# A change to a kernel

A Trainium2 kernel in Tile for eight cores. Each change is traced through the code before it is run; then its result is given, and at the end why.

## The inputs

From the reference program:

~~~python
kernel_name = 'mk_flamingo_gated_d1_seqx_r8_b4b61e'
~~~

The reference program's inputs, by name, type and shape, before any split over the cores:

~~~text
x: bfloat16 [16, 128, 128]
ctx_2048: bfloat16 [16, 128, 256]
mask_BxS2_fk1: bfloat16 [16, 128]
g_xattn: bfloat16 [1]
g_ffn: bfloat16 [1]
L0_xattn_W_src: bfloat16 [256, 256]
L0_xattn_b_src: bfloat16 [256]
L0_xattn_W_tgt: bfloat16 [128, 128]
L0_xattn_b_tgt: bfloat16 [128]
L0_xattn_W_out: bfloat16 [128, 256]
L0_xattn_b_out: bfloat16 [128]
L0_ffn_w1: bfloat16 [8, 352, 128]
L0_ffn_w2: bfloat16 [8, 128, 352]
L0_ffn_w3: bfloat16 [8, 352, 128]
L0_ffn_new_w1: bfloat16 [1, 352, 128]
L0_ffn_new_w2: bfloat16 [1, 128, 352]
L0_ffn_new_w3: bfloat16 [1, 352, 128]
L0_ffn_gate_weight: bfloat16 [8, 128]
L0_ffn_new_gate_weight: bfloat16 [1, 128]
L0_ffn_gate_bias: bfloat16 [1]
~~~

## The kernel

This version passes the check below.

~~~python
import concourse.bass as bass
import concourse.tile as tile
from concourse import mybir
BF = mybir.dt.bfloat16
F32 = mybir.dt.float32
F32R = mybir.dt.float32r
ALU = mybir.AluOpType
ACTF = mybir.ActivationFunctionType
AX = mybir.AxisListType
NEG = -1.0e30
def input_shard_spec():
    s = ("core_a", "core_b", "hbm")
    return {
        "x": (s, None, None),
        "ctx_2048": (s, None, None),
        "mask_BxS2_fk1": (s, None),
    }
class InOrder:
    def __init__(self, tc, eng):
        self.tc, self.eng = tc, eng
    def __getattr__(self, name):
        f = getattr(self.eng, name)
        def call(*a, **k):
            ins = f(*a, **k)
            self.tc.keep_in_program_order(ins)
            return ins
        return call
def kernel(tc, ins, outs):
    nc = tc.nc
    out = outs[0][:]
    ins = {k: v[tuple(slice(None) for _ in v.shape)] for k, v in ins.items()}
    NE, HID = 9, 352
    HO = (0, 128, HID - 128)
    POOL, SP = nc.gpsimd, nc.sync
    PE, DVE, ACT = InOrder(tc, nc.tensor), InOrder(tc, nc.vector), InOrder(tc, nc.scalar)
    BS = [slice(0, 128), slice(128, 256)]
    with (
        tc.sbuf_pool(name="c", bufs=1) as cp,
        tc.sbuf_pool(name="hs", bufs=8) as hp,
        tc.psum_pool(name="px", bufs=1) as px,
        tc.psum_pool(name="ps", bufs=2) as pp,
        nc.allow_non_contiguous_dma(reason="small"),
    ):
        T = lambda shape, dt, name: cp.tile(shape, dt, name=name)
        P = lambda shape, dt, name: pp.tile(shape, dt, name=name, tag="b")
        two = lambda shape, dt, name: [T(shape, dt, f"{name}{b}") for b in range(2)]
        ACT.preload_act_table_set('natural_log_exp_and_others')
        x_sb = T([128, 2, 128], BF, "x_sb")
        SP.dma_start(out=x_sb[:], in_=ins["x"].rearrange("b t d -> t b d"))
        Ws = T([128, 2, 256], BF, "Ws")
        nc.scalar.dma_start(out=Ws[:], in_=ins["L0_xattn_W_src"].rearrange("(c o) f -> o c f", c=2))
        cn = T([128, 2, 256], BF, "cn")
        SP.dma_start(out=cn[:], in_=ins["ctx_2048"].rearrange("b s f -> s b f"))
        mrow = T([128, 256], BF, "mrow")
        nc.scalar.dma_start(out=mrow[:], in_=ins["mask_BxS2_fk1"].rearrange("b s -> (b s)").partition_broadcast(128))
        Wt = T([128, 128], BF, "Wt")
        SP.dma_start(out=Wt[:], in_=ins["L0_xattn_W_tgt"])
        gg = two([128, 1], BF, "gg")
        for k, nm in enumerate(("g_xattn", "g_ffn")):
            nc.scalar.dma_start(out=gg[k][:], in_=ins[nm].partition_broadcast(128))
        Wo = T([128, 256], BF, "Wo")
        nc.scalar.dma_start(out=Wo[:], in_=ins["L0_xattn_W_out"])
        w1T = T([128, 8, HID], BF, "w1T")
        w3T = T([128, 8, HID], BF, "w3T")
        w2T = T([128, 3, 8, 128], BF, "w2T")
        for wT, nm in ((w1T, "L0_ffn_w1"), (w3T, "L0_ffn_w3")):
            SP.dma_start_transpose(out=wT[:].rearrange("p e h -> p (e h)").unsqueeze(1),
                                   in_=ins[nm].rearrange("e h d -> (e h) d"))
        w2f = ins["L0_ffn_w2"].rearrange("e d h -> (e d) h")
        SP.dma_start_transpose(out=w2T[:, 0:2].rearrange("p c e d -> p c (e d)"), in_=w2f[:, 0:256])
        SP.dma_start_transpose(out=w2T[:, 2:3].rearrange("p c e d -> p c (e d)"), in_=w2f[:, HO[2]:HID])
        rows = T([1, 512], BF, "rows")
        gb = T([1, 16], BF, "gb")
        bmask = T([128, 8], F32, "bmask")
        ident = T([128, 128], BF, "ident")
        gates = T([16, 128], BF, "gates")
        POOL.memset(ident[:], 1.0)
        POOL.affine_select(out=ident[:], in_=ident[:], pattern=[[1, 128]], base=0,
                           channel_multiplier=-1, compare_op=ALU.is_equal, fill=0.0)
        POOL.dma_start(out=rows[:, 256:384], in_=ins["L0_xattn_b_tgt"].unsqueeze(0))
        POOL.dma_start(out=rows[:, 0:256], in_=ins["L0_xattn_b_src"].unsqueeze(0))
        POOL.memset(bmask[:], 1.0)
        POOL.affine_select(out=bmask[:], in_=bmask[:], pattern=[[-16, 8]], base=0,
                           channel_multiplier=1, compare_op=ALU.is_ge, fill=0.0)
        POOL.affine_select(out=bmask[:], in_=bmask[:], pattern=[[16, 8]], base=15,
                           channel_multiplier=-1, compare_op=ALU.is_ge, fill=0.0)
        POOL.dma_start(out=rows[:, 384:512], in_=ins["L0_xattn_b_out"].unsqueeze(0))
        DVE.memset(gates[:], 0.0)
        POOL.dma_start(out=gates[0:8, :], in_=ins["L0_ffn_gate_weight"])
        POOL.dma_start(out=gates[8:9, :], in_=ins["L0_ffn_new_gate_weight"])
        DVE.memset(gb[:], 0.0)
        POOL.dma_start(out=gb[:, 8:9], in_=ins["L0_ffn_gate_bias"].unsqueeze(0))
        nat = {}
        for nm in ("w1", "w3"):
            nat[nm] = T([128, 3, 128], BF, "n" + nm)
            src = ins["L0_ffn_new_" + nm].rearrange("e h d -> (e h) d")
            POOL.dma_start(out=nat[nm][:, 0:2, :], in_=src[0:256].rearrange("(c p) d -> p c d", c=2))
            POOL.dma_start(out=nat[nm][:, 2, :], in_=src[HO[2]:HID])
        nat["w2"] = T([128, HID], BF, "nw2")
        POOL.dma_start(out=nat["w2"][:], in_=ins["L0_ffn_new_w2"].rearrange("e d h -> (e d) h"))
        POOL.memset(w2T[0:32, 2, :, :], 0.0)
        warm = T([128, 512], BF, "warm")
        DVE.memset(warm[:], 0.0)
        onesp = T([128, 128], BF, "onesp")
        DVE.memset(onesp[:], 1.0)
        ones = onesp[0:1, :]
        onesf = T([1, 128], F32, "onesf")
        DVE.memset(onesf[:], 1.0)
        ebase = T([128, 2], F32, "ebase")
        DVE.memset(ebase[:], 0.36787944117144233)
        mhalf = T([128, 1], F32, "mhalf")
        DVE.memset(mhalf[:], -0.5)
        epsc = T([128, 1], F32, "epsc")
        DVE.memset(epsc[:], 1e-5)
        vaug = two([128, 8, 17], BF, "vaug")
        DVE.memset(vaug[0][:], 1.0)
        DVE.memset(vaug[1][:], 1.0)
        identf = T([128, 128], F32, "identf")
        DVE.tensor_copy(identf[:], ident[:])
        negrow = T([128, 256], BF, "negrow")
        negcol = T([128, 2], F32, "negcol")
        mcolf = T([128, 2], F32, "mcolf")
        emask = T([128, 2], F32, "emask")
        tg = two([128, 1], F32, "tg")
        xn = two([128, 128], F32, "xn")
        xnT = two([128, 128], F32, "xnT")
        qT = two([128, 128], F32R, "qT")
        K2 = two([128, 2, 128], F32R, "K2")
        negmax = two([128, 8], BF, "negmax")
        pT = two([128, 8, 128], BF, "pT")
        uT = two([128, 128], F32, "uT")
        cw = two([128, NE], F32, "cw")
        x1nT = two([128, 128], BF, "x1nT")
        x1nTf = two([128, 128], F32, "x1nTf")
        gateT = T([128, 16], F32, "gateT")
        WsT = T([128, 2, 256], BF, "WsT")
        ctxT = two([128, 256], BF, "ctxT")
        WtT = T([128, 128], F32, "WtT")
        WoT = T([128, 2, 128], F32, "WoT")
        bo = T([1, 128], F32, "bo")
        newT = {}
        att = [px.tile([128, 512], F32, name=f"att{j}") for j in range(4)]
        x1w = [px.tile([128, 512], F32, name=f"x1_{b}") for b in range(2)]
        x1 = [t[:, 0:128] for t in x1w]
        def spin(n, w=512):
            for _ in range(n):
                PE.matmul(x1w[1][:, 0:w], warm[:, 0:128], warm[:, 0:w], start=True, stop=True)
        mvs = {}
        def ln1_stats(b):
            st = T([128, 6], F32, f"st{b}")
            DVE.bn_stats(st[:], x_sb[:, b, :])
            mv = T([128, 2], F32, f"mv{b}")
            DVE.bn_aggr(mv[:], st[:])
            rs = T([128, 1], F32, f"rs{b}")
            ACT.activation(rs[:], mv[:, 1:2], ACTF.Ln, bias=epsc[:])
            ACT.activation(rs[:], rs[:], ACTF.Exp, scale=-0.5)
            mvs[b] = (mv, rs)
        def ln1_apply(b):
            mv, rs = mvs[b]
            DVE.tensor_scalar(xn[b][:], x_sb[:, b, :], mv[:, 0:1], rs[:], ALU.subtract, ALU.mult)
        def xnt(b):
            xps = P([128, 128], F32, "xps")
            PE.transpose(xps[:], xn[b][:], identf[:])
            DVE.tensor_copy(xnT[b][:], xps[:])
        def qproj(b):
            qps = P([128, 128], F32, "qps")
            PE.matmul(qps[:], rows[:, 256:384], ones, start=True, stop=False)
            PE.matmul(qps[:], WtT[:], xnT[b][:], start=False, stop=True)
            DVE.tensor_tensor(qT[b][:], qps[:], mrow[:, BS[b]], ALU.mult)
        def mask_row(b, j):
            PE.matmul(att[j][:, 0:256].rearrange("p (a s) -> p a s", a=2), onesp[32 * j:32 * j + 1, :],
                      negrow[32 * j:32 * j + 1, BS[b]].unsqueeze(1).to_broadcast([1, 2, 128]),
                      start=True, stop=False, skip_group_check=True)
        def raw(b, j):
            r = slice(32 * j, 32 * j + 32)
            PE.matmul(att[j][:, 0:256].rearrange("p (a s) -> p a s", a=2), qT[b][r, :], K2[b][r, :, :],
                      start=False, stop=True, skip_group_check=True)
            for a in range(2):
                PE.matmul(att[j][:, 256 + a * 128:384 + a * 128], K2[b][r, a, :], qT[b][r, :],
                          start=False, stop=False, skip_group_check=True)
        def rowmax(b, j):
            DVE.tensor_reduce(negmax[b][:, 2 * j:2 * j + 2], att[j][:, 0:256].rearrange("p (a s) -> p a s", a=2),
                              AX.X, ALU.max, negate=True)
        def sub_exp(b, j):
            for a in range(2):
                h = 2 * j + a
                PE.matmul(att[j][:, 256 + a * 128:384 + a * 128],
                          negmax[b][:, h:h + 1].to_broadcast([128, 128]), ident[:],
                          start=False, stop=True, skip_group_check=True)
            ACT.activation(pT[b][:, 2 * j:2 * j + 2, :].rearrange("p a t -> p (a t)"),
                           att[j][:, 256:512], ACTF.Exp, bias=negcol[:, b:b + 1], scale=0.25)
        avs = {}
        def weigh(b, j):
            if j == 0:
                avs[b] = P([128, 8, 17], F32, "av")
            for h in (2 * j, 2 * j + 1):
                PE.matmul(avs[b][:, h, :], pT[b][:, h, :], vaug[b][:, h, :], start=True, stop=True)
        def resid(b):
            PE.matmul(x1[b], ident[:], x_sb[:, b, :], start=True, stop=False, skip_group_check=True)
            PE.matmul(x1[b], onesf[:], bo[:], start=False, stop=False, skip_group_check=True)
            PE.matmul(x1[b], xnT[b][:], WoT[:, 0, :], start=False, stop=False, skip_group_check=True)
        upd = two([128, 8, 16], F32, "upd")
        def normalize(b):
            rz = T([128, 8], F32, f"rz{b}")
            DVE.reciprocal(rz[:], avs[b][:, :, 16])
            DVE.tensor_tensor(upd[b][:], avs[b][:, :, 0:16], rz[:].unsqueeze(2).to_broadcast([128, 8, 16]), ALU.mult)
        def upd_turn(b):
            ups = P([128, 128], F32, "ups")
            PE.transpose(ups[:], upd[b][:].rearrange("p h j -> p (h j)"), identf[:])
            DVE.tensor_copy(uT[b][:], ups[:])
        def upd_out(b):
            PE.matmul(x1[b], uT[b][:], WoT[:, 1, :], start=False, stop=True, skip_group_check=True)
        def ln2_stats(b):
            st = T([128, 6], F32, f"st2{b}")
            DVE.bn_stats(st[:], x1[b])
            mv = T([128, 2], F32, f"mv2{b}")
            DVE.bn_aggr(mv[:], st[:])
            ve = T([128, 1], F32, f"ve{b}")
            DVE.tensor_scalar(ve[:], mv[:, 1:2], 1e-5, None, ALU.add)
            rs = T([128, 1], F32, f"rs2{b}")
            POOL.tensor_tensor(rs[:], ve[:], mhalf[:], ALU.pow)
            mvs[b] = (mv, rs)
        def ln2_apply(b):
            mv, rs = mvs[b]
            x1n = T([128, 128], F32, f"x1n{b}")
            DVE.tensor_scalar(x1n[:], x1[b], mv[:, 0:1], rs[:], ALU.subtract, ALU.mult)
            nps = P([128, 128], F32, "nps")
            PE.transpose(nps[:], x1n[:], identf[:])
            DVE.tensor_copy(x1nT[b][:], nps[:])
            ACT.activation(x1nTf[b][:], nps[:], ACTF.Copy)
        def route(b):
            lps = P([128, 16], F32, "lps")
            PE.matmul(lps[:, 0:NE], ones, gb[:, 0:NE], start=True, stop=False)
            PE.matmul(lps[:, 0:NE], x1nTf[b][:], gateT[:, 0:NE], start=False, stop=True)
            yield
            lg = T([128, NE], F32, f"lg{b}")
            DVE.tensor_copy(lg[:], lps[:, 0:NE])
            m8 = T([128, 8], F32, f"m8{b}")
            DVE.max(m8[:], lg[:])
            en = T([128, 2], F32, f"en{b}")
            pw = POOL.tensor_tensor(en[:], ebase[:], m8[:, 0:2], ALU.pow)
            if b == 1:
                tc.hold_ready_signals([list(range(8))], behind=pw.ins)
            yield
            i12 = T([128, 2, NE], F32, f"i12{b}")
            for k in range(2):
                DVE.tensor_scalar(i12[:, k, :], lg[:], m8[:, k:k + 1], None, ALU.is_ge)
            yield
            a = T([128, 3], F32, f"a{b}")
            DVE.tensor_scalar(a[:, 0:2], en[:], 1.0, 3.0e35, ALU.add, ALU.min)
            yield
            t = T([128, 1], F32, f"t{b}")
            DVE.scalar_tensor_tensor(t[:], a[:, 0:1], 1e-20, a[:, 1:2], ALU.mult, ALU.mult)
            DVE.tensor_tensor(a[:, 2:3], a[:, 1:2], a[:, 0:1], ALU.subtract)
            yield
            den = T([128, 1], F32, f"den{b}")
            DVE.scalar_tensor_tensor(den[:], a[:, 0:1], a[:, 1:2], t[:], ALU.add, ALU.add)
            yield
            r = T([128, 1], F32, f"r{b}")
            DVE.reciprocal(r[:], den[:])
            yield
            wk = T([128, 3], F32, f"wk{b}")
            DVE.tensor_scalar(wk[:], a[:], r[:], tg[1][:], ALU.mult, ALU.mult)
            yield
            DVE.tensor_scalar(i12[:, 1, :], i12[:, 1, :], wk[:, 0:1], None, ALU.mult)
            yield
            DVE.scalar_tensor_tensor(cw[b][:], i12[:, 0, :], wk[:, 2:3], i12[:, 1, :], ALU.mult, ALU.add)
            ready.add(b)
        ready = set()
        def new_weight(nm):
            nps = P([128, 3, 128], BF, "n" + nm + "p")
            for c in range(3):
                src = nat[nm][:, c, :] if nm != "w2" else nat[nm][:, HO[c]:HO[c] + 128]
                PE.transpose(nps[:, c, :], src, ident[:])
            newT[nm] = T([128, 3, 128], BF, "T" + nm)
            ACT.activation(newT[nm][:], nps[:], ACTF.Copy)
            if nm == "w2":
                POOL.memset(newT["w2"][0:32, 2, :], 0.0)
        live = {}
        def hidden(i):
            b, e = divmod(i, NE)
            h1, h3 = (att[2 * (i % 2) + k][:, 0:384].rearrange("p (c t) -> p c t", c=3) for k in range(2))
            for wT, nm, hps in ((w1T, "w1", h1), (w3T, "w3", h3)):
                for c in range(3):
                    w = wT[:, e, HO[c]:HO[c] + 128] if e < 8 else newT[nm][:, c, :]
                    PE.matmul(hps[:, c, :], w, x1nT[b][:], start=True, stop=True)
            live[i] = (h1, h3)
        def gate(i):
            h1, h3 = live[i]
            sl = hp.tile([128, 3, 128], BF, name="sl")
            ACT.activation(sl[:], h1, ACTF.Silu)
            H = hp.tile([128, 3, 128], BF, name="H")
            DVE.tensor_tensor(H[:], sl[:], h3, ALU.mult)
            live[i] = H
        def down(i):
            b, e = divmod(i, NE)
            H = live.pop(i)
            y = P([128, 128], F32, "y")
            for c in range(3):
                w = w2T[:, c, e, :] if e < 8 else newT["w2"][:, c, :]
                PE.matmul(y[:], H[:, c, :], w, start=(c == 0), stop=(c == 2))
            ys = hp.tile([128, 128], BF, name="ys")
            ACT.activation(ys[:], y[:], ACTF.Copy, scale=cw[b][:, e:e + 1])
            live[i] = ys
        def acc(i):
            b, e = divmod(i, NE)
            PE.matmul(x1[b], ident[:], live.pop(i)[:], start=False, stop=True, skip_group_check=True)
        def turn(ps, src):
            tp = ps.bitcast(BF)[:, 0:512].rearrange("p (c s) -> p c s", c=2)
            for c in range(2):
                for r in range(2):
                    PE.transpose(tp[:, c, r * 128:(r + 1) * 128], src[:, r, c * 128:(c + 1) * 128], ident[:])
            return tp
        def keys(b):
            for a in range(2):
                DVE.scalar_tensor_tensor(K2[b][:, a, :], kps[:, BS[b]], emask[:, a:a + 1], mrow[:, BS[b]],
                                         ALU.mult, ALU.mult)
        def tanh(k):
            ACT.activation(tg[k][:], gg[k][:], ACTF.Exp, scale=2.0)
            yield
            DVE.tensor_scalar(tg[k][:], tg[k][:], 1.0, None, ALU.add)
            yield
            DVE.reciprocal(tg[k][:], tg[k][:])
            yield
            DVE.tensor_scalar(tg[k][:], tg[k][:], -2.0, 1.0, ALU.mult, ALU.add)
            yield
        spin(5)
        ln1_stats(0)
        ln1_stats(1)
        ln1_apply(0)
        tp = turn(att[0][:], Ws)
        ACT.activation(WsT[:], tp, ACTF.Copy)
        wps = att[2][:].bitcast(BF)[:, 0:128]
        PE.transpose(wps, Wt[:], ident[:])
        ACT.activation(WtT[:], wps, ACTF.Copy)
        DVE.tensor_scalar(negrow[:], mrow[:], 0.0, NEG, ALU.is_equal, ALU.mult)
        xnt(0)
        tp = turn(att[1][:], cn)
        ACT.activation(ctxT[0][:], tp[:, 0, :], ACTF.Copy)
        DVE.tensor_copy(ctxT[1][:], tp[:, 1, :])
        mps = x1w[0][:, 0:2]
        for b in range(2):
            PE.matmul(mps[:, b:b + 1], mrow[0:1, BS[b]], ones[:, 0:1], start=True, stop=True)
        spin(1)
        qproj(0)
        kpt = P([128, 256], F32, "kps")
        kps = kpt[:]
        PE.matmul(kps, rows[:, 0:128], ones[:, 0:1].to_broadcast([1, 256]), start=True, stop=False)
        for c in range(2):
            PE.matmul(kps, WsT[:, c, 0:128], ctxT[c][:], start=False, stop=(c == 1))
        DVE.tensor_reduce(emask[:], bmask[:].rearrange("p (j a) -> p a j", a=2), AX.X, ALU.add)
        for j in range(4):
            mask_row(0, j)
        keys(0)
        vps = P([128, 2, 128], F32, "vps")
        for b in range(2):
            PE.matmul(vps[:, b, :], ones, rows[:, 128:256], start=True, stop=False)
            for c in range(2):
                PE.matmul(vps[:, b, :], ctxT[c][:, BS[b]], WsT[:, c, 128:256], start=False, stop=(c == 1))
        t0 = tanh(0)
        next(t0)
        DVE.tensor_copy(mcolf[:], mps)
        next(t0)
        for b in range(2):
            ACT.activation(vaug[b][:, :, 0:16], vps[:, b, :].rearrange("p (h j) -> p h j", h=8),
                           ACTF.Copy, scale=mcolf[:, b:b + 1])
        for j in range(4):
            raw(0, j)
        DVE.tensor_scalar(negcol[:], mcolf[:], 0.0, NEG, ALU.is_equal, ALU.mult)
        next(t0)
        ln1_apply(1)
        next(t0)
        rowmax(0, 0)
        wo_ps = x1w[0][:, 128:256].bitcast(BF).rearrange("p (c o) -> p c o", c=2)
        for c in range(2):
            PE.transpose(wo_ps[:, c, :], Wo[:, c * 128:(c + 1) * 128], ident[:])
        ACT.activation(WoT[:], wo_ps, ACTF.Copy, scale=tg[0][:])
        rowmax(0, 1)
        sub_exp(0, 0)
        keys(1)
        xnt(1)
        rowmax(0, 2)
        sub_exp(0, 1)
        rowmax(0, 3)
        sub_exp(0, 2)
        DVE.tensor_scalar(bo[:], rows[:, 384:512], tg[0][0:1, :], None, ALU.mult)
        qproj(1)
        sub_exp(0, 3)
        resid(0)
        for j in range(4):
            weigh(0, j)
        normalize(0)
        for j in range(4):
            mask_row(1, j)
        for j in range(4):
            raw(1, j)
        rowmax(1, 0)
        upd_turn(0)
        sub_exp(1, 0)
        rowmax(1, 1)
        upd_out(0)
        sub_exp(1, 1)
        rowmax(1, 2)
        ln2_stats(0)
        rowmax(1, 3)
        sub_exp(1, 2)
        sub_exp(1, 3)
        t1 = tanh(1)
        next(t1)
        ACT.preload_act_table_set('silu_and_others')
        resid(1)
        ln2_apply(0)
        for j in range(4):
            weigh(1, j)
        normalize(1)
        upd_turn(1)
        gps = P([128, 16], BF, "gps")
        PE.transpose(gps[:], gates[:], ident[0:16, 0:16])
        DVE.tensor_copy(gateT[:], gps[:])
        yo = two([128, 128], BF, "yo")
        N = 2 * NE
        def side():
            upd_out(1)
            next(t1)
            r0 = route(0)
            next(r0)
            next(t1)
            next(r0)
            yield
            ln2_stats(1)
            next(t1)
            next(r0)
            yield
            next(r0)
            next(r0)
            yield
            for _ in r0:
                yield
                next(r0, None)
            ln2_apply(1)
            yield
            r1 = route(1)
            next(r1)
            next(r1)
            yield
            next(r1)
            for _ in r1:
                yield
                next(r1, None)
        sd = side()
        pend, accs = [], []
        hidden(0)
        for i in range(N + 8):
            if i + 1 < N:
                hidden(i + 1)
            if i < N:
                gate(i)
            next(sd, None)
            if i in (4, 5, 6):
                new_weight(("w1", "w3", "w2")[i - 4])
            for _ in range(2 if len(pend) > 1 else 1):
                if pend and pend[0] // NE in ready:
                    k = pend.pop(0)
                    down(k)
                    accs.append(k)
            if i < N:
                pend.append(i)
            while len(accs) > (1 if i < N else 0):
                k = accs.pop(0)
                acc(k)
                if k == NE - 1:
                    DVE.tensor_copy(yo[0][:], x1[0])
            if not pend and not accs and i >= N:
                break
        DVE.tensor_copy(yo[1][:], x1[1])
        every = T([128, 8, 2, 128], BF, "every")
        with tc.collective(replica_groups=[list(range(8))], shared_outs=[every[:]], sems=1) as cc:
            (recv,) = cc.sems
            inc = 0
            for b in range(2):
                inc += cc.remote_dma_broadcast_einops(every[:, :, b, :], yo[b][:], remote_sem=recv,
                                                      repeat="R p f -> S p R f")
            cc.wait_inc(recv, inc, acquire=[every[:]])
        SP.dma_start(out=out.rearrange("(r b) t d -> t (r b) d", b=2),
                     in_=every[:].rearrange("p r b d -> p (r b) d"))
~~~

## The check

Each version is built for the chip and then run in the instruction-level simulator with its race detector on. The run must end, and the outputs must be finite and agree with the reference within bounds. A version can fail by a data race, a semaphore race, a deadlock, NaN or inf, wrong values, a read of memory that it has not written, or a refusal by the build. The simulator fills memory that was never written with NaN and refuses most reads of bytes that still belong to an earlier tile. Tile gives a tile its slot at its first write; tiles of one tag take their slots in the order in which the code first writes them, while other ready work may be reordered; a deadlock over slots is found when the kernel is built.

## Change 1, to the kernel above

~~~diff
--- before.py
+++ after.py
@@ -230,13 +230,13 @@
             ACT.activation(x1nTf[b][:], nps[:], ACTF.Copy)
         def route(b):
             lps = P([128, 16], F32, "lps")
-            PE.matmul(lps[:, 0:NE], ones, gb[:, 0:NE], start=True, stop=False)
-            PE.matmul(lps[:, 0:NE], x1nTf[b][:], gateT[:, 0:NE], start=False, stop=True)
+            nc.tensor.matmul(lps[:, 0:NE], ones, gb[:, 0:NE], start=True, stop=False)
+            nc.tensor.matmul(lps[:, 0:NE], x1nTf[b][:], gateT[:, 0:NE], start=False, stop=True)
             yield
             lg = T([128, NE], F32, f"lg{b}")
-            DVE.tensor_copy(lg[:], lps[:, 0:NE])
+            nc.vector.tensor_copy(lg[:], lps[:, 0:NE])
             m8 = T([128, 8], F32, f"m8{b}")
-            DVE.max(m8[:], lg[:])
+            nc.vector.max(m8[:], lg[:])
             en = T([128, 2], F32, f"en{b}")
             pw = POOL.tensor_tensor(en[:], ebase[:], m8[:, 0:2], ALU.pow)
             if b == 1:
@@ -244,36 +244,36 @@
             yield
             i12 = T([128, 2, NE], F32, f"i12{b}")
             for k in range(2):
-                DVE.tensor_scalar(i12[:, k, :], lg[:], m8[:, k:k + 1], None, ALU.is_ge)
+                nc.vector.tensor_scalar(i12[:, k, :], lg[:], m8[:, k:k + 1], None, ALU.is_ge)
             yield
             a = T([128, 3], F32, f"a{b}")
-            DVE.tensor_scalar(a[:, 0:2], en[:], 1.0, 3.0e35, ALU.add, ALU.min)
+            nc.vector.tensor_scalar(a[:, 0:2], en[:], 1.0, 3.0e35, ALU.add, ALU.min)
             yield
             t = T([128, 1], F32, f"t{b}")
-            DVE.scalar_tensor_tensor(t[:], a[:, 0:1], 1e-20, a[:, 1:2], ALU.mult, ALU.mult)
-            DVE.tensor_tensor(a[:, 2:3], a[:, 1:2], a[:, 0:1], ALU.subtract)
+            nc.vector.scalar_tensor_tensor(t[:], a[:, 0:1], 1e-20, a[:, 1:2], ALU.mult, ALU.mult)
+            nc.vector.tensor_tensor(a[:, 2:3], a[:, 1:2], a[:, 0:1], ALU.subtract)
             yield
             den = T([128, 1], F32, f"den{b}")
-            DVE.scalar_tensor_tensor(den[:], a[:, 0:1], a[:, 1:2], t[:], ALU.add, ALU.add)
+            nc.vector.scalar_tensor_tensor(den[:], a[:, 0:1], a[:, 1:2], t[:], ALU.add, ALU.add)
             yield
             r = T([128, 1], F32, f"r{b}")
-            DVE.reciprocal(r[:], den[:])
+            nc.vector.reciprocal(r[:], den[:])
             yield
             wk = T([128, 3], F32, f"wk{b}")
-            DVE.tensor_scalar(wk[:], a[:], r[:], tg[1][:], ALU.mult, ALU.mult)
-            yield
-            DVE.tensor_scalar(i12[:, 1, :], i12[:, 1, :], wk[:, 0:1], None, ALU.mult)
-            yield
-            DVE.scalar_tensor_tensor(cw[b][:], i12[:, 0, :], wk[:, 2:3], i12[:, 1, :], ALU.mult, ALU.add)
+            nc.vector.tensor_scalar(wk[:], a[:], r[:], tg[1][:], ALU.mult, ALU.mult)
+            yield
+            nc.vector.tensor_scalar(i12[:, 1, :], i12[:, 1, :], wk[:, 0:1], None, ALU.mult)
+            yield
+            nc.vector.scalar_tensor_tensor(cw[b][:], i12[:, 0, :], wk[:, 2:3], i12[:, 1, :], ALU.mult, ALU.add)
             ready.add(b)
         ready = set()
         def new_weight(nm):
             nps = P([128, 3, 128], BF, "n" + nm + "p")
             for c in range(3):
                 src = nat[nm][:, c, :] if nm != "w2" else nat[nm][:, HO[c]:HO[c] + 128]
-                PE.transpose(nps[:, c, :], src, ident[:])
+                nc.tensor.transpose(nps[:, c, :], src, ident[:])
             newT[nm] = T([128, 3, 128], BF, "T" + nm)
-            ACT.activation(newT[nm][:], nps[:], ACTF.Copy)
+            nc.scalar.activation(newT[nm][:], nps[:], ACTF.Copy)
             if nm == "w2":
                 POOL.memset(newT["w2"][0:32, 2, :], 0.0)
         live = {}
@@ -283,14 +283,14 @@
             for wT, nm, hps in ((w1T, "w1", h1), (w3T, "w3", h3)):
                 for c in range(3):
                     w = wT[:, e, HO[c]:HO[c] + 128] if e < 8 else newT[nm][:, c, :]
-                    PE.matmul(hps[:, c, :], w, x1nT[b][:], start=True, stop=True)
+                    nc.tensor.matmul(hps[:, c, :], w, x1nT[b][:], start=True, stop=True)
             live[i] = (h1, h3)
         def gate(i):
             h1, h3 = live[i]
             sl = hp.tile([128, 3, 128], BF, name="sl")
-            ACT.activation(sl[:], h1, ACTF.Silu)
+            nc.scalar.activation(sl[:], h1, ACTF.Silu)
             H = hp.tile([128, 3, 128], BF, name="H")
-            DVE.tensor_tensor(H[:], sl[:], h3, ALU.mult)
+            nc.vector.tensor_tensor(H[:], sl[:], h3, ALU.mult)
             live[i] = H
         def down(i):
             b, e = divmod(i, NE)
@@ -298,13 +298,13 @@
             y = P([128, 128], F32, "y")
             for c in range(3):
                 w = w2T[:, c, e, :] if e < 8 else newT["w2"][:, c, :]
-                PE.matmul(y[:], H[:, c, :], w, start=(c == 0), stop=(c == 2))
+                nc.tensor.matmul(y[:], H[:, c, :], w, start=(c == 0), stop=(c == 2))
             ys = hp.tile([128, 128], BF, name="ys")
-            ACT.activation(ys[:], y[:], ACTF.Copy, scale=cw[b][:, e:e + 1])
+            nc.scalar.activation(ys[:], y[:], ACTF.Copy, scale=cw[b][:, e:e + 1])
             live[i] = ys
         def acc(i):
             b, e = divmod(i, NE)
-            PE.matmul(x1[b], ident[:], live.pop(i)[:], start=False, stop=True, skip_group_check=True)
+            nc.tensor.matmul(x1[b], ident[:], live.pop(i)[:], start=False, stop=True, skip_group_check=True)
         def turn(ps, src):
             tp = ps.bitcast(BF)[:, 0:512].rearrange("p (c s) -> p c s", c=2)
             for c in range(2):
@@ -447,39 +447,36 @@
             for _ in r1:
                 yield
                 next(r1, None)
-        sd = side()
-        pend, accs = [], []
-        hidden(0)
-        for i in range(N + 8):
-            if i + 1 < N:
-                hidden(i + 1)
-            if i < N:
-                gate(i)
-            next(sd, None)
-            if i in (4, 5, 6):
-                new_weight(("w1", "w3", "w2")[i - 4])
-            for _ in range(2 if len(pend) > 1 else 1):
-                if pend and pend[0] // NE in ready:
-                    k = pend.pop(0)
-                    down(k)
-                    accs.append(k)
-            if i < N:
-                pend.append(i)
-            while len(accs) > (1 if i < N else 0):
-                k = accs.pop(0)
-                acc(k)
-                if k == NE - 1:
-                    DVE.tensor_copy(yo[0][:], x1[0])
-            if not pend and not accs and i >= N:
-                break
-        DVE.tensor_copy(yo[1][:], x1[1])
-        every = T([128, 8, 2, 128], BF, "every")
-        with tc.collective(replica_groups=[list(range(8))], shared_outs=[every[:]], sems=1) as cc:
-            (recv,) = cc.sems
-            inc = 0
-            for b in range(2):
-                inc += cc.remote_dma_broadcast_einops(every[:, :, b, :], yo[b][:], remote_sem=recv,
-                                                      repeat="R p f -> S p R f")
-            cc.wait_inc(recv, inc, acquire=[every[:]])
-        SP.dma_start(out=out.rearrange("(r b) t d -> t (r b) d", b=2),
-                     in_=every[:].rearrange("p r b d -> p (r b) d"))
+        n_sem = 2
+        evs = [T([128, 8, 128], BF, f"every{b}") for b in range(2)]
+        with tc.collective(replica_groups=[list(range(8))], shared_outs=[e[:] for e in evs], sems=2) as cc:
+            def send(b):
+                nc.vector.tensor_copy(yo[b][:], x1[b])
+                inc = cc.remote_dma_broadcast_einops(evs[b][:], yo[b][:], remote_sem=cc.sems[b],
+                                                     repeat="R p f -> S p R f")
+                cc.wait_inc(cc.sems[b], inc, acquire=[evs[b][:]])
+                SP.dma_start(out=out.rearrange("(r b) t d -> b t r d", b=2)[b], in_=evs[b][:])
+            upd_out(1)
+            next(t1)
+            for _ in route(0):
+                next(t1, None)
+            ln2_stats(1)
+            ln2_apply(1)
+            hidden(0)
+            for i in range(N + 2):
+                if i + 1 < N:
+                    hidden(i + 1)
+                if i < N:
+                    gate(i)
+                if i == 2:
+                    for _ in route(1):
+                        pass
+                if i in (4, 5, 6):
+                    new_weight(("w1", "w3", "w2")[i - 4])
+                if 1 <= i <= N:
+                    down(i - 1)
+                if i >= 2:
+                    acc(i - 2)
+                    if i - 2 == NE - 1:
+                        send(0)
+            send(1)
~~~

### Trace

1. The diff, in order.
 - `route`: the `PE.`/`DVE.` calls become `nc.tensor`/`nc.vector`; it touches `lps` (tag "b"), `lg`, `m8`, `i12`, `a`, `t`, `den`, `r`, `wk` and `cw`. `tc.hold_ready_signals` stays.
 - `new_weight`, `hidden`, `gate`, `down`, `acc`: the same replacement; they touch `att[0..3]`, `x1`, tag "b", and tags `sl`, `H`, `ys`.
 - The main loop: the `sd` generator is no longer driven. `route(0)`, `ln2_stats(1)` and `ln2_apply(1)` run before `hidden(0)`, and `route(1)` runs at i == 2.
 - The exchange: `every` [128,8,2,128] becomes `evs`, two tiles [128,8,128]. One semaphore becomes two. The whole loop moves inside `tc.collective`, and `send(b)` copies, broadcasts, waits and stores.

2. Loss of `keep_in_program_order`. Can a reordered instruction break an accumulation? `lps` is written with `start=True`, then `start=False`, on the same columns of one tile, so the second depends on the first by its write. `y` has three matmuls on one region, chained likewise. `acc` adds to `x1[b]` with `start=False`; two `acc` calls may swap with no harm to the sum beyond rounding. Each must follow `upd_out(b)`, which writes the same columns, and the `ln2_stats`/`ln2_apply` reads of `x1[b]`, by tracked accesses. These orders come from the tiles, not from the wrapper.

3. `hidden` in the bank of `att`. Each matmul is `start=True, stop=True` on its own 128 columns. The Trainium skill's PSUM page says such a start clears the written-bits of the whole bank and leaves the data. No partial sum is open in those banks: the attention sums in `att` were read by `sub_exp(1, j)` before, and `hidden(0)` must wait for those readers. Values stay intact under any order of c.

4. Bank conflicts. `hidden(i+2)` writes the banks that `gate(i)` reads: for i = 0, `att[0]` and `att[1]`, read by Silu and by the multiply. Those readers are traced before `hidden(2)`, which comes at trip i = 1, so a write-after-read edge exists. `gate(0)` Silu reads `att[0]` while the multiply reads `att[1]`, different banks. `x1[0]` and `x1[1]` are separate tiles, hence separate banks. No unordered pair is found.

5. Slots of tag "b", two of them. From the change on, the first writes in code order are: `lps`(0), `nps`(1), y0 at i=1, `lps`(1) and y1 at i=2, y2 at i=3, `nw1p` and y3 at i=4, `nw3p` and y4, `nw2p` and y5, then y6 to y17. Does any tile need a later one before its release? `lps`(0) is freed by the copy to `lg`; `nps` by two copies; `y` by the copy to `ys`, which needs `cw[b]`. `cw[0]` is complete before y0. `cw[1]` is first needed by y9 at i=10, and `route(1)` finished at i=2. No cycle is formed.

6. Slots in `hp`, eight per tag. On trip i, `gate(i)` makes `H` i, `down(i-1)` consumes `H` i-1, and `acc(i-2)` consumes `ys` i-2. At most about two are live, well under eight.

7. Loop by hand. i=0: `hidden(1)`, `gate(0)`. i=1: `hidden(2)`, `gate(1)`, `down(0)`. i=2: `hidden(3)`, `gate(2)`, `route(1)`, `down(1)`, `acc(0)`. i=7: `hidden(8)` reads `newT["w1"]` and `newT["w3"]`, made at i=4 and 5. i=9: `down(8)` reads `newT["w2"]`, made at i=6, its memset included. i=10: `acc(8)`, then `send(0)`. i=18: `down(17)`, `acc(16)`. i=19: `acc(17)`. Then `send(1)`. `live` moves from H to ys for each index before `acc` pops it. All 18 are covered once.

8. `tg[1]`. `next(t1)` ran once earlier (Exp). Now one `next` adds 1; the first yield of `route(0)` runs the reciprocal, the second the final multiply-add. `wk` is traced after the seventh yield. Both `wk` reads therefore follow the finished gate. The read stands.

9. Tables. A plain Silu may move relative to the in-order Exps. `gate(0)` needs `x1nT[0]`, whose transpose on PE follows `sub_exp(1, 3)`'s matmuls. The Trainium skill's ScalarE page says the back end puts a load before an activation that needs one. The cost is time at worst.

10. Exchange shapes. `evs[b][:]` is [128,8,128], as was `every[:, :, b, :]`. `out.rearrange(... -> b t r d)[b]` is [128,8,128], matching the store's source. Bytes per partition: 2 × 8 × 128 × 2 = 4096, equal to `every`. `yo[b]` is bf16, written by DVE from fp32 PSUM. The store reads `evs[b]` only after `acquire=[evs[b][:]]`.

11. Semaphores. Can an increment of the second broadcast meet the first wait? `send(0)` uses `cc.sems[0]`, `send(1)` uses `cc.sems[1]`, and each wait uses its own `inc`. A fast peer's second broadcast raises only semaphore 1. No shared count remains.

12. Deadlock between cores. Wait 0 on a core needs the eight first broadcasts; each depends on b=0 work plus earlier tracing, and none on any core's second broadcast. Wait 1 needs the second broadcasts, which may sit behind wait 0. The chain runs forward on all cores, with no return edge.

13. `hold_ready_signals` is now called within an open collective, in `route(1)`. Is it refused, or does it hold signals that `pw` needs? `pw` reads `ebase` and `m8[1]`, which need no peer, so holding behind it closes no cycle. If the signals were placed at entry, the tiles `evs` have no earlier user, so an early signal exposes nothing. Whether the builder objects to the call there is decided by lines not printed.

14. Weighing. Reordering, slots, shapes and counts all close. The riskiest new access is the remote write into `evs[0]` while the loop still runs; `cc.wait_inc(cc.sems[b], inc, acquire=[evs[b][:]])` with its own semaphore closes it. What remains is the builder's treatment of the late hold and of compute inside the collective. The forecast is a pass, with moderate confidence.

Verdict before the run: it passes the check (chance of passing: 64 in 100).

### Result

The version passed the check.

## Why change 1 passed

A near version read memory that it had not written, or went out of bounds:

~~~text
concourse.bass_interp.WorkerFailure: Worker process crashed during simulation: 1 (exit code 1), 2 (exit code 1), 3 (exit code 1), 4 (exit code 1), 5 (exit code 1), 6 (exit code 1), 7 (exit code 1), 8 (exit code 1)
Worker 1 raised RuntimeError: Attempt to read data for sbuf tensor cw0_195 (id: 54) accessed memory that's uninitialized
(The other workers' errors are in this exception's `raised`, and on stderr.)
~~~

From that version to this one (the hunks that bear on the fault; 3 others are left out):

~~~diff
--- before.py
+++ after.py
@@ -457,7 +457,11 @@
                 cc.wait_inc(cc.sems[b], inc, acquire=[evs[b][:]])
                 SP.dma_start(out=out.rearrange("(r b) t d -> b t r d", b=2)[b], in_=evs[b][:])
-            sd = side()
+            upd_out(1)
+            next(t1)
+            for _ in route(0):
+                next(t1, None)
+            ln2_stats(1)
+            ln2_apply(1)
             hidden(0)
-            lag = 3
             for i in range(N + 2):
                 if i + 1 < N:
@@ -465,10 +469,9 @@
                 if i < N:
                     gate(i)
-                next(sd, None)
+                if i == 2:
+                    for _ in route(1):
+                        pass
                 if i in (4, 5, 6):
                     new_weight(("w1", "w3", "w2")[i - 4])
-                if i == NE + 2:
-                    for k in range(NE):
-                        pass
                 if 1 <= i <= N:
                     down(i - 1)
~~~

The likeliest place to break is the read of the routing weights: `down` scales by `cw[b][:, e:e + 1]`, and the loop now calls `down(i - 1)` from i = 1 with no `ready` test. The original loop had `if pend and pend[0] // NE in ready`, which held `down` back until `route` had traced its last line.

In this version `for _ in route(0):` runs to the end before `hidden(0)`, so the write of `cw[0]` is traced before `down(0)`. `route(1)` ends at i = 2, and `cw[1]` is first read by `down(9)` at i = 10.

The near version stepped `side()` once per trip. `route` has nine yields. `side` takes it to yield 2 at i = 0, 3 at i = 1, 5 at i = 2, 6 at i = 3 and 8 at i = 4, and the `cw[0]` write comes at i = 5. `down(0)` to `down(3)`, at i = 1 to 4, thus read `cw[0]` before any writer in the code, and the message names `cw0_195` as uninitialized.

The deciding rule comes from the code and the message: Tile orders a read after writes already traced, so a writer traced later does not protect it.

On a chip. No chip run of this version is shown, and a pass in the simulator leaves that open.

The trace in hindsight. The forecast was right. Step 5 decided it: "`cw[0]` is complete before y0", with `cw[1]` first needed at i = 10; both recount correctly.

Step 12 is false in "which may sit behind wait 0": `cc.wait_inc` by default executes nothing and holds no engine. The store, a later access of `evs[0]`, waits for the count; the second broadcast reads `yo[1]` and writes `evs[1]`, so it is not held; the conclusion stands.

Step 2 is false in "two `acc` calls may swap": both write `x1[b]`, and Tile tracks write-after-write, the same edge the step uses for `lps`.

Step 13 rested on lines not printed; the result settles that the build accepts the late `hold_ready_signals` and compute inside the collective.

To carry over. When a loop drops a readiness test or changes how a generator is stepped, count the generator's yields against the trip of the first consumer, and check that the write is traced before that read.
